# Four-layer graph neural network over 100000 nodes and 25000 edges

A Trainium2 kernel in raw Bass, and a series of changes to it. Each change is traced through the code, then its result is given.

The kernel runs a fixed list of passes, `tgt0` to `LU`, each a loop of turns that handles four 128-row tiles at a time: 49 turns for edge passes, 196 for `nodes` and none for `index`. Each engine has its own stream: SP loads and stores, Pool gathers rows and does some elementwise work, PE transposes and multiplies, ACT evacuates PSUM and evaluates functions, and DVE computes statistics, residual sums and normalised rows. Most buffers have two halves chosen by `g.b`, and some have four slots chosen by `g.r`. Engines are ordered only by semaphores: a `Signal` counts engine steps per turn, a `Transfer` counts DMA completions over several semaphores, and a wait with `back=2` protects a half before it is reused. Between passes every engine drains and raises `seam`, and `enter` holds each engine until all five have left the pass before.

## The inputs

The reference program's inputs, by name, type and shape:

~~~text
x: float32 [100000, 128]
src: int32 [25000]
dst: int32 [25000]
edge_attr3_10x16: float32 [25000, 10, 16]
edge_weight: float32 [25000]
L0_gnn_W1: float32 [128, 160]
L0_gnn_b1: float32 [128]
L0_gnn_W2: float32 [128, 128]
L0_gnn_b2: float32 [128]
L1_gnn_W_self: float32 [128, 128]
L1_gnn_b_self: float32 [128]
L1_gnn_W_neigh: float32 [128, 128]
L1_gnn_b_neigh: float32 [128]
L2_gnn_w_s: float32 [128, 128]
L2_gnn_w_n: float32 [128, 128]
L3_gnn_W1: float32 [3, 128, 256]
L3_gnn_b1: float32 [256]
L3_gnn_W2: float32 [3, 256, 128]
L3_gnn_b2: float32 [128]
~~~

## The kernel

This version passes the check below. Parts that the changes do not touch are left out, as marked.

~~~python
from contextlib import ExitStack
import concourse.bass as bass
from concourse import mybir
F32 = mybir.dt.float32
F16 = mybir.dt.float16
I32 = mybir.dt.int32
U8 = mybir.dt.uint8
ALU = mybir.AluOpType
ACT = mybir.ActivationFunctionType
P = 128
NODES = 100000
EDGES = 25000
ATTR = 160
HID = 256
TILES = -(-EDGES // P)
QUADS = TILES // 4
SLOTS = TILES * P
FULL = EDGES // P
REST = EDGES - FULL * P
BLOCKS = -(-NODES // 512)
LAST_BLOCK = NODES - 512
PAD = 1 << 20
BINS = -(-NODES // P)
EPS = 1e-5
RING = 4
assert TILES == 4 * QUADS and QUADS % 2 == 1 and BLOCKS % 2 == 0
class Turn:
    def __init__(self, c):
        self.c, self.b, self.r = c, c & 1, c % RING
    def less(self, k):
        return Turn(self.c - k)
    def lin(self, scale, add=0):
        return scale * self.c + add
    def inside(self, n):
        return 0 <= self.c < n
# ... lines 36 to 41 left out
    def value(self, p, g, back=0, k=None):
        return g.less(back).lin(self.per[p], self.start[p] + (self.per[p] if k is None else k))
    def wait(self, eng, p, g, back=0, k=None):
        if g.c >= back:
            eng.wait_ge(self.sem, self.value(p, g, back, k))
# ... lines 47 to 54 left out
    def of(self, g):
        return self.sems[g.c % len(self.sems)]
    def wait(self, eng, p, g, back=0):
        if g.c >= back:
            g = g.less(back)
            j = g.c % len(self.sems)
            eng.wait_ge(self.sems[j], self.start[p][j] + 16 * self.n[p] * (g.c // len(self.sems) + 1))
    def wait_all(self, eng, p):
        for s, v in zip(self.sems, self.end[p]):
            eng.wait_ge(s, v)
def run_turns(n, tail, body):
    for c in range(n + tail):
        body(Turn(c))
def gnn_kernel(nc, x, src, dst, attr, ew, W1, b1, W2, b2, Wself, bself, Wneigh, bneigh, ws, wn, G1, gb1, G2, gb2, out):
    ctx = ExitStack()
    with ctx:
        def sb(name, shape, dt=F32):
            return ctx.enter_context(nc.sbuf_tensor(name, shape, dt))
        def sem(name):
            return ctx.enter_context(nc.semaphore(name))
        def dram(name, shape):
            return nc.dram_tensor(name, shape, F32).ap()
# ... lines 77 to 85 left out
        def quad_of(t, g, half=0):
            return one(t[half * SLOTS:(half + 1) * SLOTS, :].rearrange("(q p k) d -> q p k d", p=P, k=4), g)
# ... lines 88 to 127 left out
        ps = ctx.enter_context(nc.psum_tensor("ps", [P, 8, 512], F32))
# ... lines 129 to 132 left out
        SELF, NEIGH = (5, 3), (7, 6)
        HALVES = ((6, 7), (3, 5))
        FIRST = (5, 7)
        def all4(row):
            return row.unsqueeze(1).to_broadcast([P, 4, row.shape[1]])
        turns = {"tgt0": QUADS, "src0": QUADS, "nodes": BLOCKS, "index": 0, "L1": QUADS, "L2": QUADS, "T1": QUADS,
                 "T2": QUADS, "LH": QUADS, "LU": QUADS}
        PASSES = list(turns)
        AGG = ["tgt0", "L1", "L2", "T1", "T2", "LH", "LU"]
        LATE = {"tgt0": 3, "L1": 1, "L2": 1, "T1": 1, "T2": 1, "LH": 1, "LU": 1}
        def signal(name, per):
            per = per if isinstance(per, dict) else {p: 1 for p in per.split()}
            return Signal(sem(name), per, turns)
        def transfer(name, at_once=2, **n):
            return Transfer([sem(f"{name}_{j}") for j in range(at_once)], n, turns)
        x_gathered = transfer("x_gathered", tgt0=4, src0=4)
        attr_in = transfer("attr_in", RING, tgt0=1)
        out_scattered = transfer("out_scattered", RING, LU=4)
        x_in = transfer("x_in", nodes=1)
        xe_in = transfer("xe_in", RING, L1=1, L2=1, T1=1, LH=1, LU=1)
        pre_arrived = transfer("pre_arrived", T2=1)
        x3_in = transfer("x3_in", LU=1)
# ... lines 155 to 164 left out
        x3_made = signal("x3_made", "src0 nodes")
        x3b_made = signal("x3b_made", "nodes")
        bn0, mv0, rs0, y1_made = (signal(n, "src0 nodes") for n in ("bn0", "mv0", "rs0", "y1_made"))
        u2_made, bn2, mv2, tv2, rs2 = (signal(n, "src0 nodes") for n in ("u2_made", "bn2", "mv2", "tv2", "rs2"))
        y3_made, bn3, mv3, rs3, off3_made, looked_up = (
            signal(n, "nodes") for n in ("y3_made", "bn3", "mv3", "rs3", "off3_made", "looked_up"))
        x1_made, rs1, x2_made, x2_most, h_biased, off2 = (
            signal(n, "src0") for n in ("x1_made", "rs1", "x2_made", "x2_most", "h_biased", "off2"))
        same_made, ew_put, ws_turned, ws_taken, ws_max = (
            signal(n, "tgt0") for n in ("same_made", "ew_put", "ws_turned", "ws_taken", "ws_max"))
        weighed = signal("weighed", "L1 T1 T2 LH LU")
        carried = signal("carried", {p: 2 if p in ("tgt0", "LH") else 1 for p in AGG})
        step = signal("step", {"tgt0": 2, "L1": 2, "L2": 1, "LU": 3})
        off_e = signal("off_e", "tgt0")
# ... lines 179 to 208 left out
        def enter(eng, p):
            eng.wait_ge(seam, 5 * (PASSES.index(p) + 1))
# ... lines 211 to 213 left out
        def leave(eng):
            eng.drain().then_inc(seam, 1)
        def flat(t):
            return t[:].rearrange("p a k d -> p (a k d)")
# ... lines 218 to 241 left out
        LOADS, EDGE_LOADS = 15, 12
        COUNTED = [c for c in range(TILES) if c % 3 == 0]
        PUT = [c for c in range(TILES) if c % 3 != 0]
        V_COLS, V_WEIGHTS, V_BTC, V_TABLE = 1, 2, 3, 4
        block = ctx.enter_context(nc.Block())
        @block.sync
        def _(sp):
# ... lines 249 to 285 left out
            def edge_pass(p, state=None, store=None):
# ... lines 287 to 307 left out
                def turn(g):
                    state_load(g.less(-3))
                    more_load(g.less(-1))
                    g = g.less(LATE[p])
                    if not g.inside(QUADS):
                        return
                    if p == "T1":
                        lap_kept.wait(sp, p, g)
                    elif p == "T2":
                        near_kept.wait(sp, p, g)
                    elif p != "LU":
                        out_made.wait(sp, p, g)
                    if store is not None:
                        sp.dma_start(quad_of(store, g), oe[:, g.r]).then_inc(oe_st.of(g), 16)
                    if p == "T1":
                        pre_kept.wait(sp, p, g)
                        sp.dma_start(one(h_pre, g), hb[:, g.b].rearrange("p k d -> p (k d)")).then_inc(more_st.of(g), 16)
                    if p == "T2":
                        h_kept.wait(sp, p, g)
                        sp.dma_start(quad_of(state_h, g), hb[:, g.b]).then_inc(more_st.of(g), 16)
                    if p == "LH":
                        u_kept.wait(sp, p, g)
                        sp.dma_start(quad_of(lap2, g), y1[:, g.b]).then_inc(more_st.of(g), 16)
# ... lines 331 to 337 left out
                if p in more_st.n:
                    more_st.wait_all(sp, p)
                leave(sp)
            def attr_load(g):
                if not g.inside(QUADS):
                    return
                summed.wait(sp, "tgt0", g, back=RING)
                if g.c == QUADS - 1:
                    v = attr[(QUADS - 1) * 512:FULL * P, :].rearrange("(k p) d -> p k d", p=P)
# ... lines 347 to 360 left out
            def tgt0_turn(g):
# ... lines 362 to 364 left out
                if not g.inside(QUADS):
                    return
                out_made.wait(sp, "tgt0", g)
                sp.dma_start(quad_of(state1, g), outb[:, g.b]).then_inc(out_st.of(g), 16)
            enter(sp, "tgt0")
            dst_load(Turn(0))
            dst_load(Turn(1))
            for c in range(3):
                attr_load(Turn(c))
            run_turns(QUADS, LATE["tgt0"], tgt0_turn)
            out_st.wait_all(sp, "tgt0")
            leave(sp)
            def src0_turn(g):
                for signal_, g_, t, buf, tr in ((x1_made, g, state1, outb, out_st), (x2_made, g.less(1), state2, x3b, more_st),
                                                (x3_made, g.less(2), state3, x3, x3_st), (h_kept, g.less(4), state_h, hb, h_st)):
                    if g_.inside(QUADS):
                        signal_.wait(sp, "src0", g_)
                        if signal_ is x2_made:
                            x2_most.wait(sp, "src0", g_)
                        sp.dma_start(quad_of(t, g_, 1), buf[:, g_.b]).then_inc(tr.of(g_), 16)
            enter(sp, "src0")
            run_turns(QUADS, 4, src0_turn)
            for tr in (out_st, more_st, x3_st, h_st):
                tr.wait_all(sp, "src0")
            leave(sp)
            def x_load(g):
# ... lines 391 to 393 left out
            def nodes_turn(g):
                x_load(g.less(-2))
                g5 = g.less(5)
                if g5.inside(BLOCKS):
                    out_made.wait(sp, "nodes", g5)
                    if g5.c == BLOCKS - 1:
                        out_st.wait(sp, "nodes", g5, back=1)
                    sp.dma_start(block_of(out, g5), outb[:, g5.b]).then_inc(out_st.of(g5), 16)
            enter(sp, "nodes")
            x_load(Turn(0))
            x_load(Turn(1))
            run_turns(BLOCKS, 5, nodes_turn)
            out_st.wait_all(sp, "nodes")
            leave(sp)
            skip(sp, "index")
# ... lines 409 to 415 left out
        def _(pool):
            gp = nc.gpsimd
            gp.memset(zeros[:, :], 0.0).then_inc(pstep, 1)
            gp.memset(ident[:, :], 0.0)
            gp.memset(W1Tb[:, :], 0.0)
            gp.memset(zero_i[:, :], 0)
            gp.memset(put_back, 0.0)
            gp.memset(ones[:, :], 1.0).then_inc(pstep, 1)
            for n, v in enumerate((EPS / 4, EPS, EPS * EPS, 0.5)):
                gp.memset(consts[:, n:n + 1], v)
# ... lines 426 to 452 left out
            def put_weights(g):
                if not g.inside(QUADS):
                    return
                summed.wait(pool, "tgt0", g, back=RING)
                gp.tensor_copy(rows[:, g.r, :, ATTR:ATTR + 1], ew_col[:, 4 * g.c:4 * g.c + 4].unsqueeze(2))\
                    .then_inc(ew_put.sem, 1)
            def tgt0_turn(g):
                if g.c == QUADS - 4:
                    last = g.less(-3)
                    summed.wait(pool, "tgt0", last, back=RING)
                    gp.memset(rows[:, last.r, 3, 0:ATTR], 0.0).then_inc(zeroed, 1)
                put_weights(g.less(-3))
                gather("tgt0", g, x, dst_g, xin, g.b, P, x_gathered, [(step, 2)])
# ... lines 466 to 468 left out
            leave(pool)
            def make_y0(p, g):
                (x_in if p == "nodes" else x_gathered).wait(pool, p, g)
                y0_turned.wait(pool, p, g, back=2)
                bn0.wait(pool, p, g, back=2)
                if p == "src0":
                    x1_made.wait(pool, p, g, back=2)
                gp.tensor_tensor(y0[:, g.b], xin[:, g.b], all4(c0h[:, :]), ALU.add).then_inc(y0_made.sem, 1)
            def row_pass(p, n, meanwhile):
                def turn(g):
                    next_, g1, g2, g3 = g.less(-1), g.less(1), g.less(2), g.less(3)
                    if next_.inside(n):
                        make_y0(p, next_)
                    if p == "nodes" and g3.inside(n):
                        x3_made.wait(pool, p, g3)
                        y3_made.wait(pool, p, g3, back=2)
                        gp.tensor_tensor(x3b[:, g3.b], x3[:, g3.b], all4(gb2_row[:, :]), ALU.add).then_inc(x3b_made.sem, 1)
                    meanwhile(g)
                    if p == "src0" and g1.inside(n):
                        rs1.wait(pool, p, g1)
                        more_st.wait(pool, p, g1, back=2)
                        gp.tensor_scalar(x3b[:, g1.b, 3, :], y1[:, g1.b, 3, :], rs[:, 1, g1.b, 3:4], None, ALU.mult)\
                            .then_inc(x2_made.sem, 1)
                    if p == "nodes" and g2.inside(n):
                        x3_turned.wait(pool, p, g2, back=2)
                        x3b_made.wait(pool, p, g2, back=2)
                        rs2.wait(pool, p, g2)
                        for k in range(4):
                            i = gp.tensor_scalar(x3[:, g2.b, k, :], u2[:, g2.b, k, :], negm[:, g2.b, k:k + 1],
                                                 rs[:, 2, g2.b, k:k + 1], ALU.add, ALU.mult)
                        i.then_inc(x3_made.sem, 1)
                return turn
            def src_rows(g):
# ... lines 502 to 547 left out
            LEAD = 3
# ... lines 549 to 554 left out
        def _(dve):
            v = nc.vector
            links = [0]
            def link(i):
                links[0] += 1
                i.then_inc(dlink, 1)
                dve.wait_ge(dlink, links[0])
# ... lines 562 to 590 left out
            v.tensor_scalar(src_g[:, :], src_f, float(NODES - 1), None, ALU.min)
            link(v.tensor_scalar(dst_g[:, :], dst_col[:, :], float(NODES - 1), None, ALU.min))
            for j, ids in enumerate((src_g, dst_g)):
                v.tensor_scalar(t_i, ids[:, :], 7, None, ALU.logical_shift_right)
                link(v.tensor_scalar(s_i, ids[:, :], P - 1, None, ALU.bitwise_and))
                link(v.scalar_tensor_tensor(look_idx[:, :, j], s_i, float(BINS), t_i, ALU.mult, ALU.add))
            v.scalar_tensor_tensor(put_code, v_tile, float(P), v_lane, ALU.mult, ALU.add)
            link(v.tensor_copy(look_f, look_idx[:, :, 1]))
            v.tensor_tensor(put_row, t_f, look_f, ALU.add)
            v.drain().then_inc(vstep, 1)
            def one_hot(g):
                if g.c >= 2:
                    dve.wait_ge(counted, g.lin(1, -1))
                c = bass.ds(g.lin(1), 1)
                (bin_s, bin_d), (lane_s, lane_t, lane_l) = hot_bin[g.b], hot_lane[g.b]
                v.tensor_scalar(bin_s, iota_bin, a_src[:, c], None, ALU.is_equal)
                i = v.tensor_scalar(lane_s, iota_lane, b_src[:, c], mask[:, c], ALU.is_equal, ALU.mult)
                if g.c in COUNTED:
                    v.tensor_scalar(bin_d, iota_bin, a_dst[:, c], None, ALU.is_equal)
                    v.tensor_scalar(lane_t, iota_lane, b_dst[:, c], v_tile[:, c], ALU.is_equal, ALU.mult)
                    i = v.tensor_scalar(lane_l, iota_lane, b_dst[:, c], v_lane[:, c], ALU.is_equal, ALU.mult)
                i.then_inc(hots, 1)
            run_turns(TILES, 0, one_hot)
            dve.wait_ge(loaded, 16 * LOADS)
            v.tensor_scalar(center[:, :], ident[:, :], 1.0, -1.0 / P, ALU.mult, ALU.add)
            v.tensor_scalar(half_center[:, :], ident[:, :], 0.5, -0.5 / P, ALU.mult, ALU.add)
            v.tensor_tensor(G02[:, :], raw_G1[:, 0, :], raw_G1[:, 2, :], ALU.subtract)
            v.tensor_copy(Gm1[:, :], raw_G1[:, 1, :])
# ... lines 619 to 643 left out
                link(v.tensor_scalar(flat(x3b)[:, lo:lo + n], ps[:, bk, 0:n], 1.0, None, ALU.min))
                link(v.scalar_tensor_tensor(table[:, lo:lo + n, 0], ps[:, 2 + bk, 0:n], float(P), table[:, lo:lo + n, 1],
                                            ALU.mult, ALU.add))
            v.drain().then_inc(roots_in, 1)
            dve.wait_ge(astep, 2)
            link(v.reciprocal(flat(x3)[:, 0:BINS], flat(x3)[:, 0:BINS]))
            dve.wait_ge(codes_in, 16)
            v.tensor_tensor(table[:, :, 0], table[:, :, 0], put_back, ALU.add)
            link(v.tensor_tensor(table[:, :, 1], flat(x3)[:, 0:BINS], flat(x3b)[:, 0:BINS], ALU.mult))
            v.drain().then_inc(vstep, 1)
            leave(dve)
            def dev(n, b, k):
                return rs[:, n, b, k:k + 1]
            def edge_pass(p):
                two = carried.per[p] == 2
                def mark_same(g):
# ... lines 660 to 666 left out
                    v.tensor_tensor(same[:, 512 * g.c:512 * g.c + 512], dst_in[:, g.b, 1:513], dst_in[:, g.b, 0:512],
                                    ALU.is_equal).then_inc(same_made.sem, 1)
                def carry(g):
                    summed.wait(dve, p, g)
# ... lines 671 to 690 left out
                    bn_e.wait(dve, p, g)
                    for k in range(4):
                        i = v.bn_aggr(mv[:, 0, g.b, k, :], bn[:, 0, k, :])
                    i.then_inc(mv_e.sem, 1)
                def norm(g):
                    sd_e.wait(dve, p, g)
                    v.reciprocal(rs[:, 0, g.b, :], sd[:, 0, g.b, :]).then_inc(rs_e.sem, 1)
                    if p == "L1":
                        return
                    rs_e.wait(dve, p, g)
                    (out_scattered if p == "LU" else oe_st).wait(dve, p, g, back=RING)
                    for k in range(4):
                        i = v.tensor_scalar(oe[:, g.r, k, :], y1[:, g.b, k, :], mv[:, 0, g.b, k, 0:1], dev(0, g.b, k),
                                            ALU.subtract, ALU.mult)
                    i.then_inc(out_made.sem, 1)
                def stepped(i, g, k):
                    i.then_inc(step.sem, 1)
                    step.wait(dve, p, g, k=k)
                def turn(g):
                    g1, g3 = g.less(1), g.less(3)
                    late = g.less(2 if p == "tgt0" else LATE[p])
                    if p == "tgt0" and g1.inside(QUADS):
                        ws_turned.wait(dve, p, g1)
                        ws_max.wait(dve, p, g1, back=1)
                        v.tensor_scalar(tmpv[:, 0, :], ps[:, 4, 0:4], 1.0, None, ALU.max).then_inc(ws_taken.sem, 1)
                    if p == "tgt0" and g3.inside(QUADS):
                        sd_e.wait(dve, p, g3)
                        v.scalar_tensor_tensor(off3[:, g3.b, :], mv[:, 0, g3.b, :, 0], -1.0, rs[:, 0, g3.b, :],
                                               ALU.mult, ALU.mult).then_inc(off_e.sem, 1)
                    if g.inside(QUADS):
                        carry(g)
                    if p == "T2" and g.inside(QUADS):
                        first_product.wait(dve, p, g)
                        pre_arrived.wait(dve, p, g)
                        h_turned.wait(dve, p, g, back=2)
                        v.tensor_tensor(flat(hTs[g.b]), ps[:, 6:8, :].rearrange("p n c -> p (n c)"), flat(pre_in[g.b]), ALU.add)\
                            .then_inc(pre_added.sem, 1)
                    if p == "tgt0" and g1.inside(QUADS):
                        ws_taken.wait(dve, p, g1)
                        v.reciprocal(winv[:, 4 * g1.c:4 * g1.c + 4], tmpv[:, 0, :]).then_inc(ws_max.sem, 1)
                    if late.inside(QUADS):
                        finish(late)
                    if p == "tgt0":
                        mark_same(g.less(-1))
                    if rs_e.per.get(p) and late.inside(QUADS):
                        norm(late)
                def finish(g):
                    if p == "tgt0":
                        product.wait(dve, p, g)
                        stepped(v.scalar_tensor_tensor(y3[:, 0], bank(6), 0.5, all4(b2h[:, :]), ALU.mult, ALU.add), g, 1)
                        x_gathered.wait(dve, p, g)
                        out_made.wait(dve, p, g, back=2)
                        stepped(v.tensor_tensor(y1[:, g.b], y3[:, 0], xin[:, g.b], ALU.add), g, 2)
                        moments(g)
# ... lines 745 to 767 left out
                    elif p == "LH":
                        product.wait(dve, p, g)
                        xe_in.wait(dve, p, g)
                        oe_st.wait(dve, p, g, back=RING)
                        v.tensor_tensor(oe[:, g.r], bank(6), xe[:, g.r], ALU.add).then_inc(out_made.sem, 1)
                enter(dve, p)
                if p == "tgt0":
# ... lines 775 to 782 left out
            def aggregate(n, b, s):
                for k in range(4):
                    i = v.bn_aggr(mv[:, n, b, k, :], bn[:, n, k, :])
                i.then_inc(s.sem, 1)
            def row_pass(p, n):
                nodes = p == "nodes"
                def turn(g):
# ... lines 790 to 795 left out
                    if i5:
                        sd3.wait(dve, p, g5)
                        out_made.wait(dve, p, g5, back=2)
                        v.reciprocal(rs[:, 3, g5.b, :], sd[:, 3, g5.b, :]).then_inc(rs3.sem, 1)
                    if i0:
                        bn0.wait(dve, p, g)
                        aggregate(0, g.b, mv0)
                    if i5:
                        rs3.wait(dve, p, g5)
                        v.scalar_tensor_tensor(off3[:, g5.b, :], mv[:, 2, g5.b, :, 0], -1.0, rs[:, 3, g5.b, :],
                                               ALU.mult, ALU.mult).then_inc(off3_made.sem, 1)
                    if i2:
                        sd2.wait(dve, p, g2)
                        x3_made.wait(dve, p, g2, back=2)
                        v.reciprocal(rs[:, 2, g2.b, :], sd[:, 2, g2.b, :]).then_inc(rs2.sem, 1)
                    if i2 and not nodes:
                        rs2.wait(dve, p, g2)
                        v.tensor_tensor(off3[:, g2.b, :], negm[:, g2.b, :], rs[:, 2, g2.b, :], ALU.mult).then_inc(off2.sem, 1)
                    if nodes and i1:
                        look_in.wait(dve, p, g1)
                        v.tensor_scalar(looked[:, bass.ds(g1.lin(1), 1), :].rearrange("p a c -> p (a c)"), lk[:, g1.b, :],
                                        1.0, None, ALU.mult).then_inc(looked_up.sem, 1)
                    if i0:
                        sd0.wait(dve, p, g)
                        v.reciprocal(rs[:, 0, g.b, :], sd[:, 0, g.b, :]).then_inc(rs0.sem, 1)
                        rs0.wait(dve, p, g)
                        p1_made.wait(dve, p, g)
                        y1_turned.wait(dve, p, g, back=2)
                        squared.wait(dve, p, g, back=2)
                        if not nodes:
                            x2_made.wait(dve, p, g, back=2)
                        for k in range(4):
                            i = v.scalar_tensor_tensor(y1[:, g.b, k, :], bank(3)[:, k, :], dev(0, g.b, k), b1c[:, :],
                                                       ALU.mult, ALU.add)
                        i.then_inc(y1_made.sem, 1)
                        if not nodes:
                            out_st.wait(dve, p, g, back=2)
                            for k in range(4):
                                i = v.tensor_scalar(outb[:, g.b, k, :], y0[:, g.b, k, :], mv[:, 0, g.b, k, 0:1],
                                                    dev(0, g.b, k), ALU.subtract, ALU.mult)
                            i.then_inc(x1_made.sem, 1)
                    if i1:
                        p2_made.wait(dve, p, g1)
                        y1_made.wait(dve, p, g1)
                        x3_made.wait(dve, p, g1, back=2)
                        v.scalar_tensor_tensor(u2[:, g1.b], bank(4), 0.0, y1[:, g1.b], ALU.max, ALU.add)\
                            .then_inc(u2_made.sem, 1)
                    if i4:
                        p3_made.wait(dve, p, g4)
                        x3b_made.wait(dve, p, g4)
                        out_made.wait(dve, p, g4, back=2)
                        v.tensor_tensor(y3[:, g4.b], bank(7), x3b[:, g4.b], ALU.add).then_inc(y3_made.sem, 1)
                    if i1:
                        u2_made.wait(dve, p, g1)
# ... lines 850 to 859 left out
                    if i1:
                        mv2.wait(dve, p, g1)
                        v.tensor_scalar(negm[:, g1.b, :], mv[:, 1, g1.b, :, 0], -1.0, None, ALU.mult)
                        squared.wait(dve, p, g1)
                        v.scalar_tensor_tensor(tmpv[:, g1.b, :], ssum[:, g1.b, :], EPS / P, mv[:, 1, g1.b, :, 1],
                                               ALU.mult, ALU.add).then_inc(tv2.sem, 1)
                        if not nodes:
                            sd1.wait(dve, p, g1)
                            v.reciprocal(rs[:, 1, g1.b, :], sd[:, 1, g1.b, :]).then_inc(rs1.sem, 1)
                            rs1.wait(dve, p, g1)
                            more_st.wait(dve, p, g1, back=2)
                            for k in range(3):
                                i = v.tensor_scalar(x3b[:, g1.b, k, :], y1[:, g1.b, k, :], dev(1, g1.b, k), None, ALU.mult)
                            i.then_inc(x2_most.sem, 1)
                    if i3 and not nodes:
                        h_made.wait(dve, p, g3)
                        h_st.wait(dve, p, g3, back=2)
                        v.tensor_tensor(hb[:, g3.b], wide(5), all4(gb1_row[:, :]), ALU.add).then_inc(h_biased.sem, 1)
                enter(dve, p)
                run_turns(n, 5, turn)
# ... lines 880 to 903 left out
        def _(act):
# ... lines 905 to 908 left out
            act.wait_ge(alink, 1)
            a.activation(sp_col[:, :], sp_col[:, :], ACT.Exp, scale=-1.0).then_inc(alink, 1)
            act.wait_ge(alink, 2)
            a.activation(sp_col[:, :], sp_col[:, :], ACT.Ln, scale=0.5, bias=HALF).then_inc(astep, 1)
            act.wait_ge(roots_in, 1)
            a.activation(flat(x3)[:, 0:BINS], flat(x3)[:, 0:BINS], ACT.Sqrt).then_inc(astep, 1)
            leave(act)
            def keep(p, g, kept, made, free, out_ap, bk):
                made.wait(act, p, g)
                for s, back in free:
                    s.wait(act, p, g, back=back)
                a.activation(out_ap, bank(bk), ACT.Copy).then_inc(kept.sem, 1)
            def root(p, g, s, made, out_ap, in_ap, bias, scale=1.0):
                made.wait(act, p, g)
                a.activation(out_ap, in_ap, ACT.Sqrt, scale=scale, bias=bias).then_inc(s.sem, 1)
            def edge_pass(p, weight=None):
                width = HID if p == "LH" else P
                def weigh(g):
                    if weight is None or not g.inside(QUADS):
                        return
                    rows_in.wait(act, p, g)
                    for k in range(4):
                        c = 4 * g.c + k
                        i = a.activation(rows[:, g.r, k, 0:width], rows[:, g.r, k, 0:width], ACT.Copy, scale=weight[:, c:c + 1])
                    i.then_inc(weighed.sem, 1)
                def softplus_of(g):
                    log, lin, made = hTs[g.b][:, 0], hTs[g.b][:, 1], bank(FIRST[g.b])
                    first_product.wait(act, p, g)
                    product.wait(act, p, g, back=2)
                    a.activation(log, made, ACT.Abs, bias=b1_col[:, :]).then_inc(softplus.sem, 1)
                    a.activation(lin, made, ACT.Relu, bias=b1_col[:, :]).then_inc(softplus.sem, 1)
                    softplus.wait(act, p, g, k=1)
                    a.activation(log, log, ACT.Exp, scale=-1.0).then_inc(softplus.sem, 1)
                    softplus.wait(act, p, g, k=3)
                    a.activation(log, log, ACT.Ln, scale=0.5, bias=HALF).then_inc(softplus.sem, 1)
                def norm_of(g):
                    off_e.wait(act, p, g)
                    out_st.wait(act, p, g, back=2)
                    for k in range(4):
                        i = a.activation(outb[:, g.b, k, :], y1[:, g.b, k, :], ACT.Identity, bias=off3[:, g.b, k:k + 1],
                                         scale=rs[:, 0, g.b, k:k + 1])
                    i.then_inc(out_made.sem, 1)
                def root_of(g):
                    mv_e.wait(act, p, g)
                    a.activation(sd[:, 0, g.b, :], mv[:, 0, g.b, :, 1], ACT.Ln, bias=EPS4).then_inc(ln_e.sem, 1)
                    ln_e.wait(act, p, g)
                    a.activation(rs[:, 0, g.b, :], sd[:, 0, g.b, :], ACT.Exp, scale=-0.5).then_inc(sd_e.sem, 1)
                def turn(g):
                    g1, g2, g3 = g.less(1), g.less(2), g.less(3)
                    if p not in ("T1", "LU"):
                        weigh(g.less(-2))
                    if p == "tgt0":
                        if g1.inside(QUADS):
                            softplus_of(g1)
                        if g3.inside(QUADS):
                            norm_of(g3)
                        if g2.inside(QUADS):
                            root_of(g2)
                        return
                    if g.inside(QUADS):
                        take(g)
                    if p == "T1":
                        weigh(g.less(-2))
                    if p == "T1" and g1.inside(QUADS):
                        first_product.wait(act, p, g1)
                        more_st.wait(act, p, g1, back=2)
                        half = hb[:, g1.b].rearrange("p k d -> p (k d)").rearrange("p (j c) -> p j c", j=2)
                        for j in range(2):
                            i = a.activation(half[:, j, :], ps[:, HALVES[g1.b][j], :], ACT.Identity, bias=gb1_col[:, j:j + 1])
                        i.then_inc(pre_kept.sem, 1)
                    if p == "T2" and g1.inside(QUADS):
                        product.wait(act, p, g1)
                        oe_st.wait(act, p, g1, back=RING)
                        a.activation(oe[:, g1.r], bank(5), ACT.Copy).then_inc(near_kept.sem, 1)
                        h_turned.wait(act, p, g1)
                        more_st.wait(act, p, g1, back=2)
                        a.activation(hb[:, g1.b], wide(2), ACT.Copy).then_inc(h_kept.sem, 1)
                    if p in sd_e.per and g1.inside(QUADS):
                        root(p, g1, sd_e, mv_e, sd[:, 0, g1.b, :], mv[:, 0, g1.b, :, 1], EPS1)
                    if p == "LU":
                        weigh(g.less(-2))
                    if p == "L1" and g1.inside(QUADS):
                        rs_e.wait(act, p, g1)
                        oe_st.wait(act, p, g1, back=RING)
                        for k in range(4):
                            i = a.activation(oe[:, g1.r, k, :], y1[:, g1.b, k, :], ACT.Copy, scale=rs[:, 0, g1.b, k:k + 1])
                        i.then_inc(out_made.sem, 1)
                def take(g):
                    if p in ("L1", "L2"):
                        keep(p, g, turned_kept, turned, [(product, 1)], yTa[:, :, :], 4)
                    if p == "T1":
                        keep(p, g, turned_kept, turned, [(first_product, 1)], yTa[:, :, :], 4)
                        lap_turned.wait(act, p, g)
                        oe_st.wait(act, p, g, back=RING)
                        a.activation(oe[:, g.r], bank(2), ACT.Copy).then_inc(lap_kept.sem, 1)
                    if p == "T2":
                        pre_added.wait(act, p, g)
                        a.activation(flat(hTs[g.b]), flat(hTs[g.b]), ACT.Relu).then_inc(hidden.sem, 1)
                    if p == "LH":
                        product.wait(act, p, g)
                        more_st.wait(act, p, g, back=2)
                        a.activation(y1[:, g.b], bank(7), ACT.Copy).then_inc(u_kept.sem, 1)
                enter(act, p)
                if p == "tgt0":
# ... lines 1013 to 1018 left out
            def row_pass(p, n):
                nodes = p == "nodes"
                def turn(g):
                    g1, g2, g3, g4, g5 = (g.less(k) for k in (1, 2, 3, 4, 5))
                    if g.inside(n):
                        keep(p, g, y0T_kept, y0_turned, [(p1_made, 1)], yTa[:, :, :], 0)
                    if nodes and g5.inside(n):
                        root(p, g5, sd3, mv3, sd[:, 3, g5.b, :], mv[:, 2, g5.b, :, 1], EPS1)
                    if g1.inside(n):
                        keep(p, g1, y1T_kept, y1_turned, [(p2_made, 1)], yTb[:, :, :], 1)
                    if g4.inside(n) and nodes:
                        h_made.wait(act, p, g4)
                        p3_made.wait(act, p, g4, back=1)
                        for j in range(2):
                            a.activation(hT[:, j], bank(5 + j), ACT.Relu, bias=gb1_col[:, j:j + 1])\
                                .then_inc(hidden.sem, 1)
                    if g2.inside(n):
                        root(p, g2, sd2, tv2, sd[:, 2, g2.b, :], tmpv[:, g2.b, :], EPS2)
                    if g.inside(n):
                        root(p, g, sd0, mv0, sd[:, 0, g.b, :], mv[:, 0, g.b, :, 1], EPS4)
                    if g3.inside(n):
                        keep(p, g3, x3T_kept, x3_turned, [(h_made, 1)], yTc[:, :, :], 2)
                    if g1.inside(n):
                        y1_made.wait(act, p, g1)
                        tv2.wait(act, p, g1, back=2)
                        squared.wait(act, p, g1, back=1)
                        for k in range(4):
                            i = a.activation(unused[:, k, :], y1[:, g1.b, k, :], ACT.Square, accum_out=ssum[:, g1.b, k:k + 1])
                        i.then_inc(squared.sem, 1)
                        if not nodes:
                            squared.wait(act, p, g1)
                            a.activation(sd[:, 1, g1.b, :], ssum[:, g1.b, :], ACT.Sqrt, scale=1.0 / P, bias=EPS1)\
                                .then_inc(sd1.sem, 1)
                    if g2.inside(n) and not nodes:
                        off2.wait(act, p, g2)
                        x3_turned.wait(act, p, g2, back=2)
                        x3_st.wait(act, p, g2, back=2)
                        for k in range(4):
                            i = a.activation(x3[:, g2.b, k, :], u2[:, g2.b, k, :], ACT.Identity, bias=off3[:, g2.b, k:k + 1],
                                             scale=rs[:, 2, g2.b, k:k + 1])
                        i.then_inc(x3_made.sem, 1)
                    if g4.inside(n) and not nodes:
                        h_biased.wait(act, p, g4)
                        a.activation(hb[:, g4.b], hb[:, g4.b], ACT.Relu).then_inc(h_kept.sem, 1)
                    if nodes and g5.inside(n):
                        off3_made.wait(act, p, g5)
                        out_st.wait(act, p, g5, back=2)
                        for k in range(4):
                            i = a.activation(outb[:, g5.b, k, :], y3[:, g5.b, k, :], ACT.Identity,
                                             bias=off3[:, g5.b, k:k + 1], scale=rs[:, 3, g5.b, k:k + 1])
                        i.then_inc(out_made.sem, 1)
                enter(act, p)
                run_turns(n, 5, turn)
                leave(act)
# ... lines 1073 to 1080 left out
        def _(pe):
            t = nc.tensor
            pe.wait_ge(fixed, 1)
            pe.wait_ge(as_float, 1)
            for a in range(4):
                t.transpose(lists[a][:, 0:P], staged_f[:, a, 0, :], ident[:, :])
                i = t.transpose(lists[a][:, P:TILES], staged_f[0:TILES - P, a, 1, :], ident[0:TILES - P, 0:TILES - P])
            i.then_inc(listed, 1)
            def count_tile(g):
                pe.wait_ge(hots, g.lin(1, 1))
                (bin_s, bin_d), (lane_s, lane_t, lane_l) = hot_bin[g.b], hot_lane[g.b]
                for bk, lanes, bins in ((0, lane_s, bin_s), (2, lane_t, bin_d), (4, lane_l, bin_d)):
                    if bk and g.c not in COUNTED:
                        continue
                    first, last = (g.c == c for c in ((COUNTED[0], COUNTED[-1]) if bk else (0, TILES - 1)))
                    for j, (lo, n) in enumerate(((0, 512), (512, BINS - 512))):
                        i = t.matmul(ps[:, bk + j, 0:n], lanes, bins[:, lo:lo + n], start=first, stop=last)
                i.then_inc(counted, 1)
# ... lines 1099 to 1213 left out
                def turn(g):
                    sums(g.less(-1))
                    if p in ("L1", "L2", "T1") and g.inside(QUADS):
                        xe_in.wait(pe, p, g)
                        turned_kept.wait(pe, p, g, back=1)
                        turn4(p, g, turned, xe[:, g.r], 4)
                    if g.inside(QUADS):
                        first(g)
                    if p in ("tgt0", "T2") and g.less(1).inside(QUADS):
                        second(g.less(1))
# ... lines 1224 to 1228 left out
            def row_pass(p, n):
                nodes = p == "nodes"
                def turn(g):
                    g1, g3, g4 = (g.less(k) for k in (1, 3, 4))
                    if g.inside(n):
                        y0_made.wait(pe, p, g)
                        y0T_kept.wait(pe, p, g, back=1)
                        turn4(p, g, y0_turned, y0[:, g.b], 0)
                    if g1.inside(n):
                        y1_made.wait(pe, p, g1)
                        y1T_kept.wait(pe, p, g1, back=1)
                        turn4(p, g1, y1_turned, y1[:, g1.b], 1)
                    if g3.inside(n):
                        x3_made.wait(pe, p, g3)
                        x3T_kept.wait(pe, p, g3, back=1)
                        turn4(p, g3, x3_turned, x3[:, g3.b], 2)
                    if g.inside(n):
                        y0T_kept.wait(pe, p, g)
                        y1_made.wait(pe, p, g, back=1)
                        for k in range(4):
                            i = t.matmul(bank(3)[:, k, :], yTa[:, k, :], A1[:, :], start=True, stop=True)
                        i.then_inc(p1_made.sem, 1)
                    if g1.inside(n):
                        y1T_kept.wait(pe, p, g1)
                        u2_made.wait(pe, p, g1, back=1)
                        for k in range(4):
                            i = t.matmul(bank(4)[:, k, :], yTb[:, k, :], ws_sb[:, :], start=True, stop=True)
                        i.then_inc(p2_made.sem, 1)
                    if nodes and g4.inside(n):
                        hidden.wait(pe, p, g4)
                        y3_made.wait(pe, p, g4, back=1)
                        for k in range(4):
                            for j in range(2):
                                i = t.matmul(bank(7)[:, k, :], hT[:, j, k, :], V02[:, j, :], start=j == 0, stop=j == 1)
                        i.then_inc(p3_made.sem, 1)
                    if g3.inside(n):
                        x3T_kept.wait(pe, p, g3)
                        if nodes:
                            hidden.wait(pe, p, g3, back=1)
                            for j in range(2):
                                i = t.matmul(ps[:, 5 + j, :], G02[:, j * P:(j + 1) * P], yTc[:].rearrange("p k d -> p (k d)"),
                                             start=True, stop=True)
                        else:
                            h_biased.wait(pe, p, g3, back=1)
                            for k in range(4):
                                i = t.matmul(wide(5)[:, k, :], yTc[:, k, :], G02[:, :], start=True, stop=True)
                        i.then_inc(h_made.sem, 1)
                enter(pe, p)
                run_turns(n, 5, turn)
                leave(pe)
# ... lines 1279 to 1283 left out
_INS = ["x", "src", "dst", "edge_attr3_10x16", "edge_weight", "L0_gnn_W1", "L0_gnn_b1", "L0_gnn_W2", "L0_gnn_b2",
        "L1_gnn_W_self", "L1_gnn_b_self", "L1_gnn_W_neigh", "L1_gnn_b_neigh", "L2_gnn_w_s", "L2_gnn_w_n",
        "L3_gnn_W1", "L3_gnn_b1", "L3_gnn_W2", "L3_gnn_b2"]
def kernel(**inputs):
# ... lines 1288 to 1293 left out
    for name in _INS:
# ... lines 1295 to 1298 left out
        args.append(nc.dram_tensor(f"in_{name}_dram", a.shape, _mybir.dt.from_np(a.dtype), kind="ExternalInput").ap())
    args.append(nc.dram_tensor("out_0_dram", (NODES, P), _mybir.dt.float32, kind="ExternalOutput").ap())
# ... lines 1301 to 1304 left out
~~~

## The check

Each version is built for the chip and then run in the instruction-level simulator with its race detector on. The run must end, and the outputs must be finite and agree with the reference within bounds. A version can fail by a data race (a PSUM bank conflict among them), a semaphore race, a deadlock, NaN or inf, wrong values, a read of memory that it has not written, or a refusal by the build. The simulator fills memory that was never written with NaN and refuses most reads of bytes that still belong to an earlier tile.

## Change 1, to the kernel above

~~~diff
--- before.py
+++ after.py
@@ -168,8 +168,8 @@
         u2_made, bn2, mv2, tv2, rs2 = (signal(n, "src0 nodes") for n in ("u2_made", "bn2", "mv2", "tv2", "rs2"))
         y3_made, bn3, mv3, rs3, off3_made, looked_up = (
             signal(n, "nodes") for n in ("y3_made", "bn3", "mv3", "rs3", "off3_made", "looked_up"))
-        x1_made, rs1, x2_made, x2_most, h_biased, off2 = (
-            signal(n, "src0") for n in ("x1_made", "rs1", "x2_made", "x2_most", "h_biased", "off2"))
+        x1_made, x1_most, rs1, x2_made, h_biased, off2 = (
+            signal(n, "src0") for n in ("x1_made", "x1_most", "rs1", "x2_made", "h_biased", "off2"))
         same_made, ew_put, ws_turned, ws_taken, ws_max = (
             signal(n, "tgt0") for n in ("same_made", "ew_put", "ws_turned", "ws_taken", "ws_max"))
         weighed = signal("weighed", "L1 T1 T2 LH LU")
@@ -375,12 +375,12 @@
             out_st.wait_all(sp, "tgt0")
             leave(sp)
             def src0_turn(g):
-                for signal_, g_, t, buf, tr in ((x1_made, g, state1, outb, out_st), (x2_made, g.less(1), state2, x3b, more_st),
+                for signal_, g_, t, buf, tr in ((x1_made, g, state1, outb, out_st), (x2_made, g.less(2), state2, x3b, more_st),
                                                 (x3_made, g.less(2), state3, x3, x3_st), (h_kept, g.less(4), state_h, hb, h_st)):
                     if g_.inside(QUADS):
                         signal_.wait(sp, "src0", g_)
-                        if signal_ is x2_made:
-                            x2_most.wait(sp, "src0", g_)
+                        if signal_ is x1_made:
+                            x1_most.wait(sp, "src0", g_)
                         sp.dma_start(quad_of(t, g_, 1), buf[:, g_.b]).then_inc(tr.of(g_), 16)
             enter(sp, "src0")
             run_turns(QUADS, 4, src0_turn)
@@ -472,11 +472,11 @@
                 y0_turned.wait(pool, p, g, back=2)
                 bn0.wait(pool, p, g, back=2)
                 if p == "src0":
-                    x1_made.wait(pool, p, g, back=2)
+                    x1_most.wait(pool, p, g, back=2)
                 gp.tensor_tensor(y0[:, g.b], xin[:, g.b], all4(c0h[:, :]), ALU.add).then_inc(y0_made.sem, 1)
             def row_pass(p, n, meanwhile):
                 def turn(g):
-                    next_, g1, g2, g3 = g.less(-1), g.less(1), g.less(2), g.less(3)
+                    next_, g2, g3 = g.less(-1), g.less(2), g.less(3)
                     if next_.inside(n):
                         make_y0(p, next_)
                     if p == "nodes" and g3.inside(n):
@@ -484,11 +484,11 @@
                         y3_made.wait(pool, p, g3, back=2)
                         gp.tensor_tensor(x3b[:, g3.b], x3[:, g3.b], all4(gb2_row[:, :]), ALU.add).then_inc(x3b_made.sem, 1)
                     meanwhile(g)
-                    if p == "src0" and g1.inside(n):
-                        rs1.wait(pool, p, g1)
-                        more_st.wait(pool, p, g1, back=2)
-                        gp.tensor_scalar(x3b[:, g1.b, 3, :], y1[:, g1.b, 3, :], rs[:, 1, g1.b, 3:4], None, ALU.mult)\
-                            .then_inc(x2_made.sem, 1)
+                    if p == "src0" and g.inside(n):
+                        rs0.wait(pool, p, g)
+                        out_st.wait(pool, p, g, back=2)
+                        gp.tensor_scalar(outb[:, g.b, 3, :], y0[:, g.b, 3, :], mv[:, 0, g.b, 3, 0:1], rs[:, 0, g.b, 3:4],
+                                         ALU.subtract, ALU.mult).then_inc(x1_made.sem, 1)
                     if p == "nodes" and g2.inside(n):
                         x3_turned.wait(pool, p, g2, back=2)
                         x3b_made.wait(pool, p, g2, back=2)
@@ -799,6 +799,8 @@
                         v.reciprocal(rs[:, 3, g5.b, :], sd[:, 3, g5.b, :]).then_inc(rs3.sem, 1)
                     if i0:
                         bn0.wait(dve, p, g)
+                        if not nodes:
+                            x1_made.wait(dve, p, g, back=2)
                         aggregate(0, g.b, mv0)
                     if i5:
                         rs3.wait(dve, p, g5)
@@ -830,10 +832,10 @@
                         i.then_inc(y1_made.sem, 1)
                         if not nodes:
                             out_st.wait(dve, p, g, back=2)
-                            for k in range(4):
+                            for k in range(3):
                                 i = v.tensor_scalar(outb[:, g.b, k, :], y0[:, g.b, k, :], mv[:, 0, g.b, k, 0:1],
                                                     dev(0, g.b, k), ALU.subtract, ALU.mult)
-                            i.then_inc(x1_made.sem, 1)
+                            i.then_inc(x1_most.sem, 1)
                     if i1:
                         p2_made.wait(dve, p, g1)
                         y1_made.wait(dve, p, g1)
@@ -866,11 +868,6 @@
                         if not nodes:
                             sd1.wait(dve, p, g1)
                             v.reciprocal(rs[:, 1, g1.b, :], sd[:, 1, g1.b, :]).then_inc(rs1.sem, 1)
-                            rs1.wait(dve, p, g1)
-                            more_st.wait(dve, p, g1, back=2)
-                            for k in range(3):
-                                i = v.tensor_scalar(x3b[:, g1.b, k, :], y1[:, g1.b, k, :], dev(1, g1.b, k), None, ALU.mult)
-                            i.then_inc(x2_most.sem, 1)
                     if i3 and not nodes:
                         h_made.wait(dve, p, g3)
                         h_st.wait(dve, p, g3, back=2)
@@ -1026,6 +1023,12 @@
                         root(p, g5, sd3, mv3, sd[:, 3, g5.b, :], mv[:, 2, g5.b, :, 1], EPS1)
                     if g1.inside(n):
                         keep(p, g1, y1T_kept, y1_turned, [(p2_made, 1)], yTb[:, :, :], 1)
+                    if not nodes and g2.inside(n):
+                        rs1.wait(act, p, g2)
+                        more_st.wait(act, p, g2, back=2)
+                        for k in range(4):
+                            i = a.activation(x3b[:, g2.b, k, :], y1[:, g2.b, k, :], ACT.Copy, scale=rs[:, 1, g2.b, k:k + 1])
+                        i.then_inc(x2_made.sem, 1)
                     if g4.inside(n) and nodes:
                         h_made.wait(act, p, g4)
                         p3_made.wait(act, p, g4, back=1)
~~~

The change moves the fourth row of `outb` in `src0` from DVE to Pool, moves all of `x3b` there to ACT, and replaces `x2_most` with `x1_most`. Two things are to be checked: whether Pool's write of `y0[:, g.b]` in `make_y0` is ordered after Pool's read of it two turns earlier, and whether `mv` and `rs` stay unchanged until Pool has read them.

In `src0` Pool now reads `y0[:, g.b, 3, :]` for row 3 of `outb` and raises `x1_made`; this is the last thing it issues in turn 0. Turn 1 opens with `make_y0(p, next_)` for turn 2, which writes the same half of `y0`. That write waits for `y0_turned`, `bn0` and `x1_most` of turn 0. PE raises the first, `bn0` lies ahead of the `rs0` that the read itself awaits, and DVE raises `x1_most` after rows 0 to 2 without waiting for row 3. DVE's `x1_made.wait(dve, p, g, back=2)` begins only at turn 2, and Pool issues no gather between read and write.

No semaphore orders the read before the write: a data race on `y0`. A chip would not be harmed, since the Trainium skill's GPSIMD page has each Q7 core finish its own partitions' share before its next instruction.

For `mv` and `rs`, DVE's wait stands before `aggregate(0, g.b, mv0)` and the `rs` reciprocal comes later in the same stream, so both stay unchanged until Pool has read them.

Verdict: it fails with a data race.

Result: the version failed with a data race.

~~~text
RaceCondition: Single-core race (core 0)
WRITE(y0) without proper synchronization with prior op READ(y0) which is Pool instruction #416, but this WRITE is only synchronized with Pool instructions through #411.
Prior Instruction I-4314 :  PL TensorScalarPtr wait:S[rs0]>=1 out=[dt.float32@outb_set+384:[[1024, 128], [1, 128]]] in=[dt.float32@y0_set+384:[[1024, 128], [1, 128]], dt.float32@mv_set+6:[[48, 128], [1, 1]], dt.float32@rs_set+3:[[32, 128], [1, 1]]] op0=AluOpType.subtract reverse0=False op1=AluOpType.mult reverse1=False apply_transpose=False is_tensor_scalar_addr=False is_scalar_tensor_tensor=False is_tensor_tensor_scan=False negate_second_output=False  update:S[x1_made]++1
[cut]
~~~

## Change 2, to the kernel above

~~~diff
--- before.py
+++ after.py
@@ -145,7 +145,7 @@
             return Signal(sem(name), per, turns)
         def transfer(name, at_once=2, **n):
             return Transfer([sem(f"{name}_{j}") for j in range(at_once)], n, turns)
-        x_gathered = transfer("x_gathered", tgt0=4, src0=4)
+        x_gathered = transfer("x_gathered", RING, tgt0=4, src0=4)
         attr_in = transfer("attr_in", RING, tgt0=1)
         out_scattered = transfer("out_scattered", RING, LU=4)
         x_in = transfer("x_in", nodes=1)
@@ -168,8 +168,8 @@
         u2_made, bn2, mv2, tv2, rs2 = (signal(n, "src0 nodes") for n in ("u2_made", "bn2", "mv2", "tv2", "rs2"))
         y3_made, bn3, mv3, rs3, off3_made, looked_up = (
             signal(n, "nodes") for n in ("y3_made", "bn3", "mv3", "rs3", "off3_made", "looked_up"))
-        x1_made, rs1, x2_made, x2_most, h_biased, off2 = (
-            signal(n, "src0") for n in ("x1_made", "rs1", "x2_made", "x2_most", "h_biased", "off2"))
+        x1_made, x1_most, rs1, x2_made, h_biased, off2 = (
+            signal(n, "src0") for n in ("x1_made", "x1_most", "rs1", "x2_made", "h_biased", "off2"))
         same_made, ew_put, ws_turned, ws_taken, ws_max = (
             signal(n, "tgt0") for n in ("same_made", "ew_put", "ws_turned", "ws_taken", "ws_max"))
         weighed = signal("weighed", "L1 T1 T2 LH LU")
@@ -375,12 +375,12 @@
             out_st.wait_all(sp, "tgt0")
             leave(sp)
             def src0_turn(g):
-                for signal_, g_, t, buf, tr in ((x1_made, g, state1, outb, out_st), (x2_made, g.less(1), state2, x3b, more_st),
+                for signal_, g_, t, buf, tr in ((x1_made, g, state1, outb, out_st), (x2_made, g.less(2), state2, x3b, more_st),
                                                 (x3_made, g.less(2), state3, x3, x3_st), (h_kept, g.less(4), state_h, hb, h_st)):
                     if g_.inside(QUADS):
                         signal_.wait(sp, "src0", g_)
-                        if signal_ is x2_made:
-                            x2_most.wait(sp, "src0", g_)
+                        if signal_ is x1_made:
+                            x1_most.wait(sp, "src0", g_)
                         sp.dma_start(quad_of(t, g_, 1), buf[:, g_.b]).then_inc(tr.of(g_), 16)
             enter(sp, "src0")
             run_turns(QUADS, 4, src0_turn)
@@ -472,11 +472,12 @@
                 y0_turned.wait(pool, p, g, back=2)
                 bn0.wait(pool, p, g, back=2)
                 if p == "src0":
+                    x1_most.wait(pool, p, g, back=2)
                     x1_made.wait(pool, p, g, back=2)
                 gp.tensor_tensor(y0[:, g.b], xin[:, g.b], all4(c0h[:, :]), ALU.add).then_inc(y0_made.sem, 1)
             def row_pass(p, n, meanwhile):
                 def turn(g):
-                    next_, g1, g2, g3 = g.less(-1), g.less(1), g.less(2), g.less(3)
+                    next_, g2, g3 = g.less(-1), g.less(2), g.less(3)
                     if next_.inside(n):
                         make_y0(p, next_)
                     if p == "nodes" and g3.inside(n):
@@ -484,11 +485,11 @@
                         y3_made.wait(pool, p, g3, back=2)
                         gp.tensor_tensor(x3b[:, g3.b], x3[:, g3.b], all4(gb2_row[:, :]), ALU.add).then_inc(x3b_made.sem, 1)
                     meanwhile(g)
-                    if p == "src0" and g1.inside(n):
-                        rs1.wait(pool, p, g1)
-                        more_st.wait(pool, p, g1, back=2)
-                        gp.tensor_scalar(x3b[:, g1.b, 3, :], y1[:, g1.b, 3, :], rs[:, 1, g1.b, 3:4], None, ALU.mult)\
-                            .then_inc(x2_made.sem, 1)
+                    if p == "src0" and g.inside(n):
+                        rs0.wait(pool, p, g)
+                        out_st.wait(pool, p, g, back=2)
+                        gp.tensor_scalar(outb[:, g.b, 3, :], y0[:, g.b, 3, :], mv[:, 0, g.b, 3, 0:1], rs[:, 0, g.b, 3:4],
+                                         ALU.subtract, ALU.mult).then_inc(x1_made.sem, 1)
                     if p == "nodes" and g2.inside(n):
                         x3_turned.wait(pool, p, g2, back=2)
                         x3b_made.wait(pool, p, g2, back=2)
@@ -799,6 +800,8 @@
                         v.reciprocal(rs[:, 3, g5.b, :], sd[:, 3, g5.b, :]).then_inc(rs3.sem, 1)
                     if i0:
                         bn0.wait(dve, p, g)
+                        if not nodes:
+                            x1_made.wait(dve, p, g, back=2)
                         aggregate(0, g.b, mv0)
                     if i5:
                         rs3.wait(dve, p, g5)
@@ -830,10 +833,10 @@
                         i.then_inc(y1_made.sem, 1)
                         if not nodes:
                             out_st.wait(dve, p, g, back=2)
-                            for k in range(4):
+                            for k in range(3):
                                 i = v.tensor_scalar(outb[:, g.b, k, :], y0[:, g.b, k, :], mv[:, 0, g.b, k, 0:1],
                                                     dev(0, g.b, k), ALU.subtract, ALU.mult)
-                            i.then_inc(x1_made.sem, 1)
+                            i.then_inc(x1_most.sem, 1)
                     if i1:
                         p2_made.wait(dve, p, g1)
                         y1_made.wait(dve, p, g1)
@@ -866,11 +869,6 @@
                         if not nodes:
                             sd1.wait(dve, p, g1)
                             v.reciprocal(rs[:, 1, g1.b, :], sd[:, 1, g1.b, :]).then_inc(rs1.sem, 1)
-                            rs1.wait(dve, p, g1)
-                            more_st.wait(dve, p, g1, back=2)
-                            for k in range(3):
-                                i = v.tensor_scalar(x3b[:, g1.b, k, :], y1[:, g1.b, k, :], dev(1, g1.b, k), None, ALU.mult)
-                            i.then_inc(x2_most.sem, 1)
                     if i3 and not nodes:
                         h_made.wait(dve, p, g3)
                         h_st.wait(dve, p, g3, back=2)
@@ -1026,6 +1024,12 @@
                         root(p, g5, sd3, mv3, sd[:, 3, g5.b, :], mv[:, 2, g5.b, :, 1], EPS1)
                     if g1.inside(n):
                         keep(p, g1, y1T_kept, y1_turned, [(p2_made, 1)], yTb[:, :, :], 1)
+                    if not nodes and g2.inside(n):
+                        rs1.wait(act, p, g2)
+                        more_st.wait(act, p, g2, back=2)
+                        for k in range(4):
+                            i = a.activation(x3b[:, g2.b, k, :], y1[:, g2.b, k, :], ACT.Copy, scale=rs[:, 1, g2.b, k:k + 1])
+                        i.then_inc(x2_made.sem, 1)
                     if g4.inside(n) and nodes:
                         h_made.wait(act, p, g4)
                         p3_made.wait(act, p, g4, back=1)
~~~

The change gives `x_gathered` `RING` semaphores, moves the fourth row of `outb` in `src0` to Pool and all of `x3b` there to ACT. Two things are to be checked: whether every `x_gathered` wait in `tgt0` and `src0` matches its semaphore's count, and whether `y0`, `mv` and `rs` stay unchanged until both readers signalling `x1_most` and `x1_made` finish.

`of` and `wait` both pick `g.c % len(self.sems)`, so turns g and g+4 share a semaphore. A turn makes 4 gathers of 16, 64 in all. Over 49 `tgt0` turns semaphore 0 takes 13 turns, 832, and each other takes 12, 768; turn 48 waits for 64 * (48 // 4 + 1) = 832. `src0` adds to `self.start[p][j]`, a base per pass and semaphore, so unequal ends do not mix. Waits ask for a turn's full 64, which the Trainium skill's DMA page requires before data has landed, and with two halves of `xin` no turns in flight share a semaphore.

`y0[:, g.b]` is read by PE (`y0_turned`), for statistics (`bn0`), by DVE (`x1_most`) and by Pool (`x1_made`); `make_y0` waits for all four with `back=2`. `aggregate(0, g.b, mv0)` follows `x1_made` of turn g-2 directly and `x1_most` through `bn0` of the new `y0`. `rs` is rewritten after `sd0`, hence later still. SP stores `outb` after both signals, and `y1`, which ACT now reads for `x3b`, is rewritten only after `x2_made`.

Verdict: it passes the check.

Result: the version passed the check.

## Change 3, on top of change 2

~~~diff
--- before.py
+++ after.py
@@ -145,7 +145,7 @@
             return Signal(sem(name), per, turns)
         def transfer(name, at_once=2, **n):
             return Transfer([sem(f"{name}_{j}") for j in range(at_once)], n, turns)
-        x_gathered = transfer("x_gathered", RING, tgt0=4, src0=4)
+        x_gathered = transfer("x_gathered", tgt0=4, src0=4)
         attr_in = transfer("attr_in", RING, tgt0=1)
         out_scattered = transfer("out_scattered", RING, LU=4)
         x_in = transfer("x_in", nodes=1)
~~~

The change returns `x_gathered` from `RING` semaphores to the default two, so that turns two apart share one. Two things are to be checked: whether a turn's gathers have landed and all waits on them have passed before the gathers two turns later increment the same semaphore, and whether the `src0` wait values start from the counts that the odd `QUADS` turns of `tgt0` leave.

`xin` has two halves picked by `g.b`, and two semaphores now follow the same parity. In `tgt0` the call `gather("tgt0", g, x, dst_g, xin, g.b, P, x_gathered, [(step, 2)])` ties a turn's gathers to `step` of two turns before. DVE's second `step` increment comes from `y3[:, 0] + xin[:, g.b]`, issued after `x_gathered.wait(dve, p, g)`, so that wait has passed with all 64 counts in. In `src0` Pool waits in `make_y0` before it reads `xin[:, g.b]`, and a gather two turns later overwrites that half. The lines of that gather are left out and unchanged, and the kernel above passes with them and the same two semaphores, so the gather follows the read. Neighbouring turns may overlap but use different semaphores, which meets the Trainium skill's DMA page: one semaphore per slot in flight.

With 49 turns, semaphore 0 takes 25 turns of 64, 1600, and semaphore 1 takes 24, 1536. `wait` adds to `self.start[p][j]`, kept per pass and per semaphore, so `src0` turn 0 asks for 1664 and turn 1 for 1600. The last `tgt0` wait and the first `src0` turn meet on semaphore 0, but `enter` needs `seam` at 10, after DVE has left `tgt0`.

Verdict: it passes the check.

Result: the version passed the check.
